# A change to a kernel

A Trainium2 kernel in raw Bass for eight cores. Each change is traced through the code before it is run; then its result is given, and at the end why.

## The inputs

From the reference program:

~~~python
kernel_name = 'mk_seq_postln_d4_jaxref_r8_7d17a3'
~~~

The reference program's inputs, by name, type and shape, before any split over the cores:

~~~text
L0_attn_x: float32 [16, 256, 128]
L0_attn_Wq: float32 [128, 128]
L0_attn_bq: float32 [128]
L0_attn_Wdown: float32 [128, 32]
L0_attn_bdown: float32 [32]
L0_attn_Wup: float32 [32, 256]
L0_attn_bup: float32 [256]
L0_attn_Wout: float32 [128, 128]
L0_attn_bout: float32 [128]
L0_ffn_wg1: float32 [128, 32]
L0_ffn_bg1: float32 [32]
L0_ffn_wg2: float32 [32, 8]
L0_ffn_w_in: float32 [8, 128, 256]
L0_ffn_w_out: float32 [8, 256, 128]
L1_attn_w_down_q: float32 [64, 128]
L1_attn_w_down_kv: float32 [64, 128]
L1_attn_w_up_q: float32 [1024, 64]
L1_attn_w_up_k: float32 [1024, 64]
L1_attn_w_up_v: float32 [1024, 64]
L1_attn_w_out: float32 [128, 1024]
L1_attn_ln_scale: float32 [128]
L1_attn_ln_bias: float32 [128]
L1_ffn_g_shared: float32 [128]
L1_ffn_W1_s: float32 [2, 128, 512]
L1_ffn_b1_s: float32 [2, 512]
L1_ffn_W2_s: float32 [2, 512, 128]
L1_ffn_b2_s: float32 [2, 128]
L1_ffn_g_routed: float32 [128]
L1_ffn_W1_r: float32 [8, 128, 512]
L1_ffn_b1_r: float32 [8, 512]
L1_ffn_W2_r: float32 [8, 512, 128]
L1_ffn_b2_r: float32 [8, 128]
L1_ffn_centroids: float32 [128, 8]
L2_attn_in_proj_w: float32 [512, 128]
L2_attn_conv_w: float32 [256, 4]
L2_attn_conv_b: float32 [256]
L2_attn_x_proj_w: float32 [40, 256]
L2_attn_dt_proj_w: float32 [256, 8]
L2_attn_dt_proj_b: float32 [256]
L2_attn_A_log: float32 [256, 16]
L2_attn_D: float32 [256]
L2_attn_out_proj_w: float32 [128, 256]
L2_ffn_shared_w1: float32 [512, 128]
L2_ffn_shared_w2: float32 [128, 512]
L2_ffn_experts_w1: float32 [8, 512, 128]
L2_ffn_experts_w2: float32 [8, 128, 512]
L2_ffn_gate_w: float32 [8, 128]
L3_attn_Wq: float32 [128, 128]
L3_attn_bq: float32 [128]
L3_attn_Wk: float32 [128, 128]
L3_attn_bk: float32 [128]
L3_attn_Wv: float32 [128, 128]
L3_attn_bv: float32 [128]
L3_attn_Wo: float32 [128, 128]
L3_attn_bo: float32 [128]
L3_ffn_w_gate: float32 [352, 128]
L3_ffn_w_up: float32 [352, 128]
L3_ffn_w_down: float32 [128, 352]
~~~

## The kernel

This version passes the check below. Parts that the changes do not touch are left out, as marked.

~~~python
from collections import namedtuple
from contextlib import ExitStack
import concourse.bass as bass
from concourse import mybir
F32, F32R, BF16 = mybir.dt.float32, mybir.dt.float32r, mybir.dt.bfloat16
ALU = mybir.AluOpType
ACT = mybir.ActivationFunctionType
AX = mybir.AxisListType
P = 128
NCORES = 8
SEQS, T, D = 16, 256, 128
S = SEQS // NCORES
NTOK = S * T
KC = T // P
NTILE = NTOK // P
# ... lines 16 to 21 left out
class Room(ExitStack):
# ... lines 23 to 25 left out
    def __call__(self, name, shape, dt=F32):
        return self.enter_context(self.nc.sbuf_tensor(f"{self.tag}_{name}", shape, dt, side=self.side))
class Chain:
    def __init__(self, eng, sem):
        self.eng, self.sem, self.k = eng, sem, 0
    def __call__(self, ins):
        self.k += 1
        ins.then_inc(self.sem, 1)
# ... lines 34 to 38 left out
class Tail:
# ... lines 40 to 42 left out
        self.cols = slice(s * T, (s + 1) * T)
        def sem(name):
            return prog.semaphore(f"{room.tag}_{name}{s}")
# ... lines 46 to 70 left out
    def act(self, act):
        act.wait_ge(self.xt_ps, 1)
        act.activation(self.prog.XH[:, self.cols], self.turn_ps, ACT.Copy).then_inc(self.xh_kept, 1)
# ... lines 74 to 120 left out
class Program:
    def __init__(self, nc, ins, out):
        self.nc, self.ins, self.out = nc, ins, out
        self.group_sems = []
    def build(self):
        nc = self.nc
        with ExitStack() as c:
# ... lines 128 to 130 left out
            self.idF = c.enter_context(nc.sbuf_tensor("idF", [P, P], F32))
            self.id2 = c.enter_context(nc.sbuf_tensor("id2", [P, P], F32))
            self.mhalf = c.enter_context(nc.sbuf_tensor("mhalf", [P, 8], F32))
            self.still = c.enter_context(nc.sbuf_tensor("still", [P, T], BF16))
# ... lines 135 to 202 left out
    def norm_stats(self, link, y, st, mv, ve, n, eps):
        v = self.nc.vector
        for t in range(n):
            ins = v.bn_stats(st[:, t, :], y[:, t, :])
# ... lines 207 to 209 left out
        for t in range(n):
            ins = v.bn_aggr(mv[:, t, :], st[:, t, :])
# ... lines 212 to 214 left out
    def load_x(self, first):
# ... lines 216 to 220 left out
        def sync(sp):
            sp.dma_start(xt_in, I["xt"]).then_inc(xt_loaded, 16)
            first.sync(sp)
            sp.dma_start(self.idF[:], I["ident"]).then_inc(self.ident_loaded, 16)
# ... lines 225 to 231 left out
        def scalar(act):
            first.scalar(act, 0)
            act.wait_ge(xt_loaded, 16)
            act.activation(self.XH[:], xt_in, ACT.Copy).then_inc(self.x_high, 1)
# ... lines 236 to 242 left out
    def head_attention(self, sb):
        nc, I, ps = self.nc, self.ins, self.ps
        H, DH, DL = 16, 8, 32
        SCALE = 1.0 / float(DH) ** 0.5
        def sem(name):
            return self.semaphore("a0_" + name)
# ... lines 249 to 267 left out
        def setup_scalar(act, part):
            if part == 0:
                act.dma_start(w_in[:], I["a0_w"]).then_inc(w_loaded, 16)
            else:
                act.wait_ge(up_loaded, 16)
                act.activation(uh[:], up_in[:], ACT.Copy).then_inc(up_high, 1)
# ... lines 274 to 283 left out
        def main(load):
# ... lines 285 to 292 left out
            bA, bB, bC, bD = ([ps[4 * s + n] for s in range(S)] for n in range(4))
# ... lines 294 to 318 left out
            def gpsimd(pool, ahead):
                load.gpsimd(pool)
                for s in range(S):
                    for k in range(2):
                        pool.wait_ge(products[s], k + 1)
                        pool.tensor_tensor(qkv[s][:, k, :], rope_t[s][:, 2 * k, :], rope_t[s][:, 2 * k + 1, :],
                                           ALU.add).then_inc(qk_done[s], 1)
# ... lines 326 to 334 left out
            def scalar(act, ahead):
                load.scalar(act)
                act.wait_ge(tables_loaded, TABLES)
                for s in range(S):
                    act.wait_ge(lat_ps[s], 1)
                    act.activation(lat_h[s][:], bB[s][0:DL, 0:T], ACT.Identity, bias=vec[0:DL, 2:3]).then_inc(lat_half[s], 1)
                for s in range(S):
                    for t in range(KC):
# ... lines 343 to 346 left out
                        act.activation(key_view(n), tok[n][:, D:2 * D].rearrange("p (g d) -> p g d", g=H),
                                       ACT.Copy).then_inc(tok_kept, 1)
                for s in range(S):
                    act.wait_ge(v_ps[s], 1)
                    act.activation(qkv[s][:, 2, :], bB[s][:, T:2 * T], ACT.Identity, bias=vec[:, 5:6]).then_inc(v_done[s], 1)
                ahead(act, slice(0, 1))
                for n in SHIFTED:
                    act.wait_ge(shifted, at(SHIFTED, n))
                    act.activation(pe_[:, n, :, :], s_[:, n, :, :], ACT.Exp, scale=SCALE).then_inc(exp_done, 1)
                    if n == SHIFTED[-2]:
                        ahead(act, slice(1, None))
                for s in range(S):
                    act.wait_ge(ont_ps[s], 1)
                    act.activation(ot[s][:], bB[s][:, 0:T], ACT.Copy).then_inc(ont_kept[s], 1)
                for s in range(S):
                    tail[s].act(act)
            def tensor(pe, ahead):
# ... lines 364 to 369 left out
                def latents():
# ... lines 371 to 379 left out
                    for s in range(S):
                        nc.tensor.matmul(bB[s][0:DL, 0:T], down_h, x_parts(s)[1], start=False, stop=True).then_inc(lat_ps[s], 1)
# ... lines 382 to 384 left out
                def raised(s, r, out):
                    cols = slice(r * D, (r + 1) * D)
                    return mm3(nc, out, uh[:, cols], ul[:, cols], lat_h[s][:], lat_l[s][:])
                def keys(s):
                    pe.wait_ge(lat_split[s], 1)
                    raised(s, 0, bC[s][:, 0:T])
                    raised(s, 1, bC[s][:, T:2 * T]).then_inc(k_ps[s], 1)
# ... lines 392 to 447 left out
                for s in range(S):
                    raised(s, 2, bB[s][:, T:2 * T]).then_inc(v_ps[s], 1)
# ... lines 450 to 464 left out
            def vector(dve, ahead):
# ... lines 466 to 470 left out
                for s in range(S):
                    dve.wait_ge(lat_half[s], 1)
                    v.scalar_tensor_tensor(lat_l[s][:], bB[s][0:DL, 0:T], vec[0:DL, 2:3], lat_h[s][:].bitcast(F32),
                                           ALU.add, ALU.subtract).then_inc(lat_split[s], 1)
                def rope(s, k):
# ... lines 476 to 479 left out
                    v.scalar_tensor_tensor(rope_t[s][:, 2 * k + 1, :], bank[s][:, T:2 * T], vec[:, 3 * k + 1:3 * k + 2],
                                           sin, ALU.add, ALU.mult).then_inc(products[s], 1)
# ... lines 482 to 507 left out
                def pv_products(n):
                    dve.wait_ge(exp_done, at(SHIFTED, n))
                    v.tensor_reduce(den[:, n, :], pe_[:, n, :, :], AX.X, ALU.add).then_inc(dchain, 1)
# ... lines 511 to 517 left out
                    else:
# ... lines 519 to 521 left out
                        v.tensor_reduce(out_view(n), prod[:, n, :].rearrange("p (h d g) -> p h d g", h=H, d=DH), AX.X,
                                        ALU.add).then_inc(dchain, 1)
# ... lines 524 to 561 left out
    def mixture(self, sb, router, act_fn, n_shared, ht, rms=False, biases=False, turned=True,
                high_by="scalar"):
        nc, I, ps, tag = self.nc, self.ins, self.ps, sb.tag
        NR = 8
# ... lines 566 to 568 left out
        NB = NTOK
# ... lines 570 to 576 left out
        GK = 32
# ... lines 578 to 580 left out
        def sem(name):
            return self.semaphore(f"{tag}_{name}")
        wr_in, wrh, wrl = sb("wr_in", [P, R]), sb("wrh", [P, R], F32R), sb("wrl", [P, R], F32R)
        rank = sb("rank", [P, NR])
        sel = sb("sel", [2 * GK, NR * P], F32R)
# ... lines 586 to 608 left out
        def setup_scalar(act):
            for e in range(EARLY):
                act.wait_ge(first_loaded[e], 16)
                act.activation(w_h[:, e, :], w_in[:, e, :], ACT.Copy).then_inc(first_high, 1)
# ... lines 613 to 615 left out
            act.activation(wrh[:], wr_in[:], ACT.Copy).then_inc(wr_high, 1)
# ... lines 617 to 622 left out
        def setup_gpsimd(pool):
            pool.dma_start(sel[:], I[f"{tag}_sel"]).then_inc(sel_loaded, 16)
# ... lines 625 to 638 left out
        def main():
# ... lines 640 to 646 left out
            if rms:
                st, mv, ve, rs, xn = (sb("st", [P, NTILE, 6]), sb("mv", [P, NTILE, 2]), sb("ve", [P, NTILE]),
                                      sb("rs", [P, NTILE]), sb("xn", [P, NTILE, D]))
                RH, RL = sb("RH", [P, 2, NB], F32R), sb("RL", [P, 2, NB], F32R)
# ... lines 651 to 688 left out
            def gpsimd(pool, ahead):
# ... lines 690 to 693 left out
                if rms:
                    pool.wait_ge(sse, 1)
                    pool.tensor_tensor(rs[:], ve[:], self.mhalf[:, 0:NTILE], ALU.pow).then_inc(rrs, 1)
                for e in range(NE):
# ... lines 698 to 700 left out
                    if acc_count(r) > 1 and 0 <= r < NR - 1:
                        pool.wait_ge(o_read, r + 1)
                        pool.wait_ge(acc_done, acc_count(r) - 1)
                        pool.tensor_tensor(acc[:], acc[:], tmp[:, r % 2, :], ALU.add).then_inc(acc_done, 1)
# ... lines 705 to 709 left out
            def scalar(act, ahead):
                def split(e):
# ... lines 712 to 715 left out
                    act.activation(w_h[:, e % WR, :], w_in[:, e % RAW, :], ACT.Copy).then_inc(w_high, 1)
# ... lines 717 to 719 left out
                def score():
                    act.wait_ge(shifted, 1)
                    act.activation(te[:], ta[:], ACT.Sigmoid if router == "sigmoid" else ACT.Exp).then_inc(exp_done, 1)
                if router != "mlp":
                    score()
                if rms:
                    act.wait_ge(rnt_ps, 1)
                    for g in range(2):
                        act.activation(RH[:, g, :], ps[bG][:], ACT.Copy, scale=gains[:, g:g + 1]).then_inc(rh_done, 1)
                for k in range(NU):
# ... lines 730 to 737 left out
                    if rounded_by_scalar(k):
# ... lines 739 to 741 left out
                        act.activation(hh[:, k % HR, :], hidden, ACT.Copy).then_inc(h_high_act, 1)
                    if k == GT:
                        act.wait_ge(gt_ps, 1)
                        act.activation(gst[:], ps[bR][0:2 * GK, :], ACT.Copy).then_inc(gt_high, 1)
                    for r in range(NR):
                        if gate_at(r) == k:
# ... lines 748 to 750 left out
                            act.activation(gsb[:, r % GB, :], ps[bG][:], ACT.Copy).then_inc(gbc_kept, 1)
# ... lines 752 to 754 left out
                    if n_shared and k == n_shared * ht + LAG - 1:
# ... lines 756 to 759 left out
                        act.activation(acc[:], ps[bO[0]][:], ACT.Copy).then_inc(acc_done, 1)
# ... lines 761 to 763 left out
            def tensor(pe, ahead):
# ... lines 765 to 795 left out
                def gate(r):
# ... lines 797 to 802 left out
                    nc.tensor.matmul(ps[bG][:], sel[:, r * P:(r + 1) * P], gst[:], start=True, stop=True).then_inc(gbc_ps, 1)
# ... lines 804 to 853 left out
                def turn_out(s, src, stop):
                    for t in range(KC):
                        cols = slice(s * T + t * P, s * T + (t + 1) * P)
# ... lines 857 to 869 left out
            def vector(dve, ahead):
# ... lines 871 to 916 left out
                def gated(r):
# ... lines 918 to 923 left out
                    if r == NR - 1:
                        for s in range(S):
                            cols = slice(s * T, (s + 1) * T)
                            v.tensor_tensor(out[:, cols], src[:, cols], gsb[:, r % GB, cols], ALU.mult).then_inc(last_gated, 1)
# ... lines 928 to 940 left out
                if rms:
                    link(self.norm_stats(link, self.X, st, mv, ve[:], NTILE, 1.1920929e-07))
                    link(v.tensor_tensor(st[:, :, 0], mv[:, :, 0], mv[:, :, 0], ALU.mult))
                    v.tensor_tensor(ve[:], ve[:], st[:, :, 0], ALU.add).then_inc(sse, 1)
# ... lines 945 to 994 left out
    def latent_attention(self, sb):
        nc, I, ps = self.nc, self.ins, self.ps
# ... lines 997 to 1011 left out
        def sem(name):
            return self.semaphore("a1_" + name)
# ... lines 1014 to 1017 left out
        sel_in, sel = sb("sel_in", [P, 2 * P]), sb("sel", [P, 2 * P], F32R)
# ... lines 1019 to 1027 left out
        def setup_scalar(act):
            for n in range(NUP):
                act.wait_ge(up_loaded[n], 16)
                act.activation(UH[:, n, :], up_in[:, n, :], ACT.Copy).then_inc(up_high, 1)
            act.wait_ge(loaded, 80)
            act.activation(wdh[:], wd_in[:], ACT.Copy).then_inc(wd_high, 1)
# ... lines 1034 to 1047 left out
        def main():
# ... lines 1049 to 1051 left out
            RT, NP = 4, 6
# ... lines 1053 to 1108 left out
            def gpsimd(pool, ahead):
                pool.wait_ge(ve_done, 1)
                pool.tensor_tensor(rs[:], ve[:], self.mhalf[:, 0:NTILE], ALU.pow).then_inc(rs_done, 1)
                for c in range(STEPS):
                    for r in range(2) if c < NG else ():
                        m = 2 * c + r
                        pool.wait_ge(rt_done, m + 1)
                        if m >= RT:
                            pool.wait_ge((qlow_done, klow_done)[r], (m - RT) // 2 + 1)
                            if r:
                                pool.wait_ge(hi_done, m - RT + 1)
                        pool.tensor_tensor(qk[:, m % RT, :], rt[:, m % RT, 0:T], rt[:, m % RT, T:2 * T], ALU.add).then_inc(add_done, 1)
# ... lines 1121 to 1137 left out
            def scalar(act, ahead):
                for i in range(S):
                    act.wait_ge(hf_done, i + 1)
                    act.activation(hh[:, i * T:(i + 1) * T], hf[:, i * T:(i + 1) * T], ACT.Copy).then_inc(hh_done, 1)
                for i in range(S):
                    act.wait_ge(c_ps, i + 1)
                    act.activation(C[:, :, i * T:(i + 1) * T], ps[bLAT[i]][:].rearrange("p (r t) -> p r t", r=2),
                                   ACT.Copy).then_inc(ch_done, 1)
                def exp(n):
# ... lines 1147 to 1149 left out
                    act.activation(pt[:, n % NP, :], ps[bST[n % 2]][:], ACT.Exp, scale=SCALE).then_inc(exp_done, 1)
                def high(g, r):
# ... lines 1152 to 1155 left out
                    act.activation((QH, KH)[r][:, g % RQK, :], qk[:, m % RT, :], ACT.Copy).then_inc(hi_done, 1)
                def turned(w):
# ... lines 1158 to 1162 left out
                    act.activation(ot[:, j:j + 2, :], ps[bOT[w]][:].rearrange("p (j t) -> p j t", j=2),
                                   ACT.Copy).then_inc(ot_kept, 1)
                for c in range(STEPS):
# ... lines 1166 to 1174 left out
                    if batch_at(c) is not None:
# ... lines 1176 to 1179 left out
                        act.activation(nm[:, b % 2, :], ps[bM][:, 0:T], ACT.Copy).then_inc(nm_kept, 1)
                    for i, k, half in values_at(c):
                        act.wait_ge(v_ps, values_before(i, k, half) + 1)
                        if i:
                            act.wait_ge(pv_done, (half + 1) * H // 2)
                        bank = bMISC if i else bPV[k]
                        act.activation(va[:, k, half * 8:(half + 1) * 8, 0:DH], ps[bank][:].rearrange("p (h d) -> p h d", d=DH),
                                       ACT.Copy).then_inc(v_kept, 1)
# ... lines 1188 to 1202 left out
            def tensor(pe, ahead):
# ... lines 1204 to 1210 left out
                for i in range(S):
                    pe.wait_ge(hl_done, i + 1)
                    cols = slice(i * T, (i + 1) * T)
# ... lines 1214 to 1217 left out
                def project(g, r):
# ... lines 1219 to 1223 left out
                    cols, col = slice(i * T, (i + 1) * T), slice(j * P, (j + 1) * P)
                    for sw in range(2):
                        out = ps[bQK[r]][:, sw * T:(sw + 1) * T]
                        nc.tensor.matmul(out, UH[:, 2 * r + sw, col], C[:, r, cols], start=True, stop=False)
                        m = nc.tensor.matmul(out, UL[:, 2 * r + sw, col], C[:, r, cols], start=False, stop=True)
                    m.then_inc(qk_ps, 1)
                def values(i, k, half):
                    if i:
                        pe.wait_ge(v_kept, values_before(i, k, half))
                        pe.wait_ge(ot_kept, issued["turns"])
                    elif half:
# ... lines 1235 to 1239 left out
                    t, col = slice(i * T + k * P, i * T + (k + 1) * P), slice(half * 512, (half + 1) * 512)
# ... lines 1241 to 1255 left out
                def turn_maxima(b):
                    pe.wait_ge(max_done, HPB * (b + 1))
                    for t in range(KC):
                        m = nc.tensor.transpose(ps[bM][:, t * P:(t + 1) * P], negm[:, b % 2, t, :], self.idF[:])
                    m.then_inc(nm_ps, 1)
                def scores(g):
# ... lines 1262 to 1267 left out
                    for u, rows in enumerate(HEAD_ROWS):
                        nc.tensor.matmul(ps[bST[u]][:].rearrange("p (k t) -> p k t", k=KC), sel[rows, g % 2 * P:(g % 2 + 1) * P],
                                         nm[rows, b % 2, :].unsqueeze(1).broadcast_to([P // 2, KC, T]), start=True, stop=False)
                    for k in range(KC):
                        kt, cols = slice(k * P, (k + 1) * P), slice(k * T, (k + 1) * T)
                        for kk, qq in ((KH, QH), (KL, QH), (KH, QL)):
                            last = k == KC - 1 and qq is QL
                            for u, rows in enumerate(HEAD_ROWS):
                                m = nc.tensor.matmul(ps[bST[u]][:, cols], kk[rows, j, kt], qq[rows, j, :], start=False, stop=last)
# ... lines 1277 to 1291 left out
                def turn_heads(w):
# ... lines 1293 to 1296 left out
                    elif w == LAST_TURNS[0]:
# ... lines 1298 to 1303 left out
                    for e in range(2):
                        j = 2 * w % NJ + e
                        for t in range(KC):
                            m = nc.tensor.transpose(ps[bOT[w]][:, e * T + t * P:e * T + (t + 1) * P],
                                                    o[:, t, 2 * j:2 * j + 2, :].rearrange("p h d -> p (h d)"), self.idF[:])
# ... lines 1309 to 1323 left out
                for c in range(STEPS):
# ... lines 1325 to 1347 left out
                    for i, k, half in values_at(c):
                        values(i, k, half)
# ... lines 1350 to 1364 left out
            def vector(dve, ahead):
                v = nc.vector
                link = Chain(dve, chain)
                self.norm_stats(link, self.X, st, mv, ve[:], NTILE, LN_EPS).then_inc(ve_done, 1)
                dve.wait_ge(rs_done, 1)
                for t in range(NTILE):
# ... lines 1371 to 1373 left out
                for i in range(S):
                    cols = slice(i * T, (i + 1) * T)
                    v.tensor_scalar(hf[:, cols], ps[bPRE][:, cols], ln[:, 0:1], ln[:, 1:2], ALU.mult, ALU.add).then_inc(hf_done, 1)
                for i in range(S):
                    cols = slice(i * T, (i + 1) * T)
                    dve.wait_ge(hh_done, i + 1)
                    v.tensor_tensor(hl[:, cols], hf[:, cols], hh[:, cols].bitcast(F32), ALU.subtract).then_inc(hl_done, 1)
                for i in range(S):
                    cols = slice(i * T, (i + 1) * T)
                    dve.wait_ge(ch_done, i + 1)
                    for r, rows in enumerate(LO_ROWS):
                        m = v.tensor_tensor(C[rows, r, cols], ps[bLAT[i]][rows, r * T:(r + 1) * T],
                                            C[rows, r, cols].bitcast(F32), ALU.subtract)
                    m.then_inc(cl_done, 1)
                def product(g, r):
                    m = 2 * g + r
                    dve.wait_ge(qk_ps, m + 1)
                    if m >= RT:
                        dve.wait_ge(add_done, m - RT + 1)
                    v.tensor_tensor(rt[:, m % RT, :], ps[bQK[r]][:], cs[:], ALU.mult).then_inc(rt_done, 1)
                def q_low(g):
                    dve.wait_ge(hi_done, 2 * g + 1)
                    v.tensor_tensor(QL[:, g % RQK, :], qk[:, 2 * g % RT, :], QH[:, g % RQK, :].bitcast(F32),
# ... lines 1397 to 1403 left out
                def normalise(g):
                    i, j = divmod(g, NJ)
# ... lines 1406 to 1416 left out
                def quantise(n):
                    k, part = divmod(n, PIECES)
                    def scaled(ins):
                        ins.then_inc(fw_scale, 1)
# ... lines 1421 to 1462 left out
                tail[1].dve_stats(dve, link)
                tail[1].dve_norm(dve)
                tail[1].dve_low(dve)
            return Engines(sync, gpsimd, scalar, tensor, vector)
        return setup, main
    def selective_scan(self, sb):
        nc, I, ps = self.nc, self.ins, self.ps
# ... lines 1470 to 1476 stand in the diff
        w_in, wh, wl = sb("w_in", [P, 4 * P]), sb("wh", [P, 4 * P], F32R), sb("wl", [P, 4 * P], F32R)
        xp_w, dt_w, out_w = sb("xp_w", [P, NCH, P]), sb("dt_w", [P, NCH * P]), sb("out_w", [P, NCH, D])
        sel = sb("sel", [64, 2 * NST * P], F32R)
        cw, cvec, a_log, am = sb("cw", [P, NCH, KCONV]), sb("cvec", [P, NCH, 3]), sb("a_log", [P, NCH, NST]), sb("a", [P, NCH, NST])
        w_loaded, loaded, sel_loaded, w_high = (sem("weights_loaded"), sem("constants_loaded"), sem("selectors_loaded"),
                                                sem("weights_high"))
        loads = ((xp_w, "m2_xp"), (dt_w, "m2_dt"), (out_w, "m2_out"), (cw, "m2_cw"), (cvec, "m2_cvec"), (a_log, "m2_alog"))
# ... lines 1484 to 1487 left out
        def setup_scalar(act):
            act.wait_ge(w_loaded, 16)
            act.activation(wh[:], w_in[:], ACT.Copy).then_inc(w_high, 1)
        def selectors_gpsimd(pool):
            pool.dma_start(sel[:], I["m2_sel"]).then_inc(sel_loaded, 16)
# ... lines 1493 to 1496 left out
            pool.wait_ge(sel_loaded, 16)
        setup = (Engines(setup_sync, setup_gpsimd, setup_scalar, idle, idle),
                 Engines(idle, selectors_gpsimd, idle, idle, idle))
        def main():
            sz, xt, delta, dx, cv = (sb(n, [P, NCH, NB]) for n in ("sz", "xt", "delta", "dx", "cv"))
            bc, bc_hi, dbl = sb("bc", [64, NB], F32R), sb("bc_hi", [64, NB], F32R), sb("dbl", [P, NB])
# ... lines 1503 to 1511 stand in the diff
            dbl_ps, dt_kept, bc_kept, bc_low, dp_ps = (sem("bcdt_ready"), sem("dt_kept"), sem("bc_high"), sem("bc_low"),
                                                       sem("dt_ready"))
            ab_done, en_done, rl_done, lw_done, dx_done = (sem("abs_done"), sem("exp_done"), sem("relu_done"), sem("ln_done"),
                                                           sem("delta_ready"))
            b_ps, c_ps, c_kept = sem("b_broadcast"), sem("c_broadcast"), sem("c_kept")
# ... lines 1517 to 1522 stand in the diff
            def gpsimd(pool, ahead):
                ahead(pool)
                for q in range(NQ):
                    n = q // NCH
                    pool.wait_ge(h_done, q + 1)
                    pool.wait_ge(c_kept, n + 1)
                    if q >= RC:
                        pool.wait_ge(sum_done, q - RC + 1)
                    pool.tensor_tensor(hc[:, q % RC, :], h[:, q % RH, :], cs[:, n % 2, :], ALU.mult).then_inc(hc_done, 1)
                for s in range(S):
                    tail[s].pool(pool)
            def scalar(act, ahead):
                for k in range(NCH):
                    act.wait_ge(xz_ps, NCH + k + 1)
                    act.activation(sz[:, k, :], ps[bZ[k]][:], ACT.Silu).then_inc(sz_done, 1)
                for k in range(NCH):
                    act.wait_ge(conv_done, k + 1)
                    act.activation(xt[:, k, :], cv[:, k, :], ACT.Silu, bias=cvec[:, k, 0:1]).then_inc(xt_done, 1)
                act.wait_ge(dbl_ps, 1)
                act.activation(dbl[DT, :], ps[bDBL][DT, :], ACT.Copy).then_inc(dt_kept, 1)
# ... lines 1543 to 1548 stand in the diff
                    act.activation(ab[:, k, :], ps[bDP[k]][:], ACT.Abs, bias=cvec[:, k, 1:2]).then_inc(ab_done, 1)
                for k in range(NCH):
                    act.wait_ge(ab_done, k + 1)
                    act.activation(en[:, k, :], ab[:, k, :], ACT.Exp, scale=-1.0).then_inc(en_done, 1)
                for k in range(NCH):
                    act.activation(rl[:, k, :], ps[bDP[k]][:], ACT.Relu, bias=cvec[:, k, 1:2]).then_inc(rl_done, 1)
                for k in range(NCH):
                    act.wait_ge(en_done, k + 1)
# ... lines 1557 to 1575 stand in the diff
                for bank, k in ((bX[0], 0), (bX[1], 1), (bZ[0], 2), (bZ[1], 3)):
                    s = slice(k * P, (k + 1) * P)
                    mm3(nc, ps[bank][:], wh[:, s], wl[:, s], self.XH[:], self.XL[:]).then_inc(xz_ps, 1)
                ahead(pe)
                for k in range(NCH):
                    pe.wait_ge(xt_done, k + 1)
                    m = nc.tensor.matmul(ps[bDBL][:], xp_w[:, k, :], xt[:, k, :], start=(k == 0), stop=(k == NCH - 1))
                m.then_inc(dbl_ps, 1)
                pe.wait_ge(dt_kept, 1)
                for k in range(NCH):
# ... lines 1586 to 1608 stand in the diff
                for s in range(S):
                    tail[s].pe_residual()
                for s in range(S):
                    pe.wait_ge(y_done, s + 1)
                    for t in range(KC):
                        for k in range(NCH):
                            m = nc.tensor.matmul(tail[s].out_ps[:, t * P:(t + 1) * P],
# ... lines 1616 to 1618 left out
                self.keep_running(ps[bB[0]], 12)
                for s in range(S):
                    tail[s].pe(pe)
                self.keep_running(ps[bB[0]], 8)
            def vector(dve, ahead):
                v = nc.vector
                link = Chain(dve, chain)
                for k in range(NCH):
# ... lines 1627 to 1629 left out
                    for back in range(1, KCONV):
                        w = cw[:, k, KCONV - 1 - back:KCONV - back]
                        m = v.scalar_tensor_tensor(dst[:, :, back:], src[:, :, 0:T - back], w, dst[:, :, back:], ALU.mult, ALU.add)
# ... lines 1633 to 1636 left out
                dve.wait_ge(bc_kept, 1)
                v.tensor_tensor(bc[32:64, :], ps[bDBL][32:64, :], bc_hi[32:64, :].bitcast(F32), ALU.subtract).then_inc(bc_low, 1)
                for k in range(NCH):
                    dve.wait_ge(en_done, k + 1)
                    v.tensor_scalar(one[:, k, :], en[:, k, :], 1.0, 1.0, ALU.add, ALU.subtract).then_inc(one_done, 1)
                for k in range(NCH):
                    dve.wait_ge(rl_done, k + 1)
                    v.tensor_tensor(rl[:, k, :], rl[:, k, :], en[:, k, :], ALU.add).then_inc(sp_step, 1)
# ... lines 1645 to 1648 left out
                for k in range(NCH):
                    dve.wait_ge(lw_done, k + 1)
                    dve.wait_ge(sp_step, NCH + k + 1)
                    v.tensor_tensor(delta[:, k, :], rl[:, k, :], lw[:, k, :], ALU.add).then_inc(delta_done, 1)
                for k in range(NCH):
                    dve.wait_ge(delta_done, k + 1)
                    v.tensor_tensor(dx[:, k, :], delta[:, k, :], xt[:, k, :], ALU.mult).then_inc(dx_done, 1)
                    if k == 0:
# ... lines 1657 to 1681 stand in the diff
                    for k in range(NCH):
                        m = v.scalar_tensor_tensor(y[:, k, cols], xt[:, k, cols], cvec[:, k, 2:3], ps[bY[k]][:, cols],
                                                   ALU.mult, ALU.add)
                    link(m)
                    v.tensor_tensor(y[:, :, cols], y[:, :, cols], sz[:, :, cols], ALU.mult).then_inc(y_done, 1)
                for s in range(S):
                    tail[s].dve_stats(dve, link)
# ... lines 1689 to 1694 left out
    def window_attention(self, sb):
        nc, I, ps = self.nc, self.ins, self.ps
# ... lines 1697 to 1700 left out
        def sem(name):
            return self.semaphore("a3_" + name)
# ... lines 1703 to 1716 left out
        def setup_scalar(act):
            act.wait_ge(w_loaded, 16)
            act.activation(wh[:], w_in[:], ACT.Copy).then_inc(w_high, 1)
# ... lines 1720 to 1726 left out
        def main():
# ... lines 1728 to 1731 left out
            bA, bB, bC, bD = [ps[0], ps[4]], [ps[1], ps[5]], [ps[2], ps[6]], [ps[3], ps[7]]
            tail = [Tail(self, sb, s, bB[s][:, T:2 * T], None) for s in range(S)]
# ... lines 1734 to 1756 left out
            def scalar(act, ahead):
# ... lines 1758 to 1761 left out
                for s in range(S):
                    act.wait_ge(v_ps[s], 1)
                    act.activation(vp[s][:, W - 1:], bB[s][:, 0:T], ACT.Identity, bias=vec[:, 2:3]).then_inc(v_kept[s], 1)
                ahead(act)
                for s in range(S):
                    act.wait_ge(shifted[s], 1)
                    act.activation(e[s][:], e[s][:], ACT.Exp, scale=SCALE).then_inc(exp_done[s], 1)
            def tensor(pe, ahead):
# ... lines 1770 to 1773 left out
                for s in range(S):
                    xh, xl = self.XH[:, s * T:(s + 1) * T], self.XL[:, s * T:(s + 1) * T]
                    mm3(nc, bB[s][:, 0:T], wh[:, 2 * D:], wl[:, 2 * D:], xh, xl).then_inc(v_ps[s], 1)
                for s in range(S):
                    pe.wait_ge(prod_done[s], 1)
                    nc.tensor.matmul(bC[s][:], heads[:], prod[s][:, 0:2, :].rearrange("p j t -> p (j t)"), start=True, stop=True)
# ... lines 1780 to 1783 left out
                for s in range(S):
                    pe.wait_ge(den_done[s], 1)
                    for t in range(KC):
                        mm = nc.tensor.matmul(bD[s][:, t * H:(t + 1) * H], den[s][:, t * P:(t + 1) * P], self.idF[:, 0:P:DH],
                                              start=True, stop=True)
                    mm.then_inc(dent_ps[s], 1)
                for s in range(S):
                    pe.wait_ge(rec_done[s], 1)
                    for t in range(KC):
                        mm = nc.tensor.matmul(bD[s][:, T + t * P:T + (t + 1) * P],
                                              recw[s][:, t, :, :].rearrange("p h d -> p (h d)"), self.idF[:],
# ... lines 1795 to 1799 left out
                for s in range(S):
                    pe.wait_ge(on_done[s], 1)
                    for t in range(KC):
                        mm = nc.tensor.matmul(bB[s][:, T + t * P:T + (t + 1) * P], on[s][:, t * P:(t + 1) * P], wo[:],
                                              start=False, stop=(t == KC - 1))
                    mm.then_inc(tail[s].y_ps, 1)
            def vector(dve, ahead):
# ... lines 1807 to 1812 left out
                for s in range(S):
                    dve.wait_ge(s_ps[s], 1)
                    v.memset(bC[s][:, T:T + 1], PAST)
                    link(v.memset(bA[s][:, 0:2], PAST))
                    link(v.tensor_reduce(m[s][:], bC[s][:].rearrange("p (j t) -> p t j", j=2), AX.X, ALU.max))
                    link(v.tensor_tensor(m[s][:], m[s][:], bA[s][:, 0:T], ALU.max))
                    v.tensor_tensor(e[s][:, 0:2, :], bC[s][:].rearrange("p (j t) -> p j t", j=2),
                                    m[s][:].unsqueeze(1).broadcast_to([P, 2, T]), ALU.subtract)
                    v.tensor_tensor(e[s][:, 2, :], bA[s][:, 0:T], m[s][:], ALU.subtract).then_inc(shifted[s], 1)
                for s in range(S):
                    dve.wait_ge(exp_done[s], 1)
                    v.tensor_reduce(den[s][:], e[s][:].rearrange("p j t -> p t j"), AX.X, ALU.add).then_inc(den_done[s], 1)
# ... lines 1825 to 1832 left out
                for s in range(S):
                    dve.wait_ge(pv0_done[s], 1)
                    dve.wait_ge(pv_done[s], 1)
                    v.tensor_reduce(o[s][:], pv[s][:].rearrange("p j t -> p t j"), AX.X, ALU.add).then_inc(o_done[s], 1)
# ... lines 1837 to 1847 left out
    def fp4_mlp(self, sb):
        nc, I, ps = self.nc, self.ins, self.ps
        NCH = WIDE // P
# ... lines 1851 to 1853 left out
        def sem(name):
            return self.semaphore("f3_" + name)
# ... lines 1856 to 1858 left out
        def turn_weights():
            turned, kept = sem("weightsT_ready"), sem("weightsT_kept")
            banks = ps[7], ps[3], ps[7]
            def scalar(act):
                for k, (dst, bank) in enumerate(zip((wg[:], wu[:], wd[:].rearrange("p c d -> p (c d)")), banks)):
                    act.wait_ge(turned, k + 1)
                    act.activation(dst, bank[:, 0:NIP], ACT.Copy).then_inc(kept, 1)
            def tensor(pe):
                for k, bank in enumerate(banks):
                    if bank in banks[:k]:
                        pe.wait_ge(kept, banks.index(bank) + 1)
                    for j in range(NCH):
                        m = nc.tensor.transpose(bank[:, j * P:(j + 1) * P],
                                                self.wq[:, (k * NCH + j) * P:(k * NCH + j + 1) * P], self.idF[:])
                    m.then_inc(turned, 1)
                pe.wait_ge(kept, 2)
            return Engines(idle, idle, scalar, tensor, idle)
        def main():
# ... lines 1877 to 1885 left out
            xqt_ps, xqt_kept, gu_ps, silu_done, h_done = (both(sem, "xqT_ready"), both(sem, "xqT_kept"), both(sem, "gate_up_ready"),
                                                         both(sem, "silu_done"), both(sem, "h_done"))
# ... lines 1888 to 1906 left out
            def scalar(act, ahead):
                for s in range(S):
                    fp4[s].act_sign(act, self.X[:, s * KC:(s + 1) * KC, :].rearrange("p c d -> p (c d)"), NX, sign_done[s])
                def input_turned(s):
                    act.wait_ge(xqt_ps[s], 1)
                    act.activation(xqt[s][:], bank[s][0][:, 0:T], ACT.Copy).then_inc(xqt_kept[s], 1)
# ... lines 1913 to 1915 left out
                input_turned(0)
                silu(0, 0)
                input_turned(1)
# ... lines 1919 to 1921 left out
                for s in range(S):
                    act.wait_ge(ss_done[s], 1)
                    act.wait_ge(h_done[s], 1)
                    fp4[s].act_sign(act, h[s][:], NH, sign_done[s])
                for s in range(S):
                    act.wait_ge(hqt_ps[s], 1)
                    act.activation(hqt[s][:, 0:2, :], bank[s][0][:].rearrange("p (c t) -> p c t", c=2), ACT.Copy)
                    act.activation(hqt[s][:, 2, :], bank[s][1][:, 0:T], ACT.Copy).then_inc(hqt_kept[s], 1)
            def tensor(pe, ahead):
# ... lines 1931 to 1948 left out
                for s in range(S):
                    pe.wait_ge(h_done[s], 1)
# ... lines 1951 to 1964 left out
            def vector(dve, ahead):
                v = nc.vector
                link = Chain(dve, chain)
                def scaled(s, n):
                    def done(ins):
                        ins.then_inc(scale_done[s], 1)
# ... lines 1971 to 1982 left out
                for s in range(S):
# ... lines 1984 to 1986 left out
                    m.then_inc(h_done[s], 1)
                for s in range(S):
                    dve.wait_ge(h_done[s], 1)
# ... lines 1990 to 2003 left out
def layout_weights(inp):
# ... lines 2005 to 2034 left out
    for tag, shared in (("f0", 0), ("f1", 2), ("f2", 1)):
        a[tag + "_rank"] = np.broadcast_to(np.arange(8, 0, -1).astype(np.float32), (P, 8))
        sel = np.zeros((2, 32, 8, P), np.float32)
# ... lines 2038 to 2064 left out
    sel = np.zeros((P, 2, P), np.float32)
# ... lines 2066 to 2076 left out
    sel = np.zeros((64, 32, P), np.float32)
    for n in range(32):
        sel[n, n] = sel[32 + n, n] = 1
# ... lines 2080 to 2093 left out
def kernel(**inputs):
# ... lines 2095 to 2101 left out
    ins = {k[3:]: nc.dram_tensor(k, v.shape, mybir.dt.from_np(v.dtype), kind="ExternalInput").ap()
# ... lines 2103 to 2107 left out
~~~

## The check

Each version is built for the chip and then run in the instruction-level simulator with its race detector on. The run must end, and the outputs must be finite and agree with the reference within bounds. A version can fail by a data race, a semaphore race, a deadlock, NaN or inf, wrong values, a read of memory that it has not written, or a refusal by the build. The simulator fills memory that was never written with NaN and refuses most reads of bytes that still belong to an earlier tile. The race detector takes semaphore waits and drains, with what follows from them, as order. Queue order serves between TensorE's matmuls and transposes, except in the row-tile case below; on another engine it does not order a compute instruction's write after an earlier compute instruction's read, whatever the distance. It also counts as data races, when nothing orders them, two engines on one PSUM bank and 32-partition quadrant, reads included; two matmuls from different row tiles of one tiling mode into one bank and quadrant; and two Pool instructions in which different Q7 cores both read or both write the same 16 partitions, the cores being counted from each operand's start partition. A wait on an engine's compute instruction covers its earlier compute instructions. Most reads of SBUF or PSUM bytes last written under another tensor's name are refused, padding included.

## Change 1, to the kernel above

~~~diff
--- before.py
+++ after.py
@@ -1470,7 +1470,8 @@
         NST, KCONV, NCH = 16, 4, 2
         NB = NTOK
         NQ = NST * NCH
-        RA, RD, RH, RC = 2, 3, 4, 3
+        RA, RD, RH, RC, RT = 2, 3, 4, 3, 2
+        BY_VECTOR = (0, 1, 4, 7, 10, 13)
         DT = slice(64, 96)
         def sem(name):
             return self.semaphore("m2_" + name)
@@ -1503,9 +1504,14 @@
             ab, en, rl, one, lw = (sb(n, [P, NCH, NB]) for n in ("abs", "en", "relu", "one", "log"))
             dbu, h, hc, cs = (sb(n, [P, k, NB]) for n, k in (("dbu", RD), ("h", RH), ("hc", RC), ("cs", 2)))
             y = sb("gated", [P, NCH, NB])
+            dxt, bt = sb("dx_turned", [P, NTILE, NCH * P]), sb("b_turned", [P, NTILE, NST])
+            turned = sb("input_turned", [P, RT, NTILE, NCH * P])
+            dAs = sb("decay", [P, RA, NB])
             bX, bZ, bDBL, bDP, bB, bC, bY = (4, 7), (5, 6), 0, (4, 7), (0, 1), (2, 3), (5, 6)
             tail = [Tail(self, sb, s, ps[bank][:, 0:T], ps[bank][:, T:2 * T]) for s, bank in zip(range(S), (7, 4))]
             dA = [ps[bank][:] for bank in bDP]
+            def decay(q):
+                return dA[q % RA] if q // NCH in BY_VECTOR else dAs[:, q % RA, :]
             def after_first(t):
                 return t.rearrange("p (s t) -> p s t", s=S)[:, :, 1:]
             xz_ps, sz_done, conv_done, xt_done = sem("xz_ready"), sem("z_silu"), sem("conv_done"), sem("x_silu")
@@ -1517,6 +1523,14 @@
             dA_done, dbu_done, h_done, hc_done, sum_done = (sem("decay_ready"), sem("input_ready"), sem("state_ready"),
                                                            sem("readout_ready"), sem("readout_summed"))
             one_done, sp_step, delta_done = sem("one_plus_exp"), sem("softplus_step"), sem("softplus_done")
+            bt_ps, bt_kept, dxt_ps, dxt_kept = sem("bT_ready"), sem("bT_kept"), sem("dxT_ready"), sem("dxT_kept")
+            turned_done, input_ps = sem("turned_input_ready"), sem("input_back")
+            def vector_steps(n):
+                return sum(m in BY_VECTOR for m in range(n))
+            def scalar_steps(n):
+                return n - vector_steps(n)
+            def bank_users(b, n):
+                return [m for m in range(n) if m not in BY_VECTOR or b == 0]
             y_done, chain, a_exp, a_neg = sem("gated_ready"), sem("dve_chain"), sem("a_exp"), sem("a_negated")
             def sync(sp, ahead):
                 ahead(sp)
@@ -1543,6 +1557,8 @@
                 act.activation(bc[0:32, :], ps[bDBL][0:32, :], ACT.Copy)
                 act.activation(bc_hi[32:64, :], ps[bDBL][32:64, :], ACT.Copy).then_inc(bc_kept, 1)
                 act.activation(am[:, 0, :], a_log[:, 0, :], ACT.Exp)
+                act.wait_ge(bt_ps, 1)
+                act.activation(bt[:], ps[bC[1]][:, 0:NTILE * NST].rearrange("p (t n) -> p t n", t=NTILE), ACT.Copy).then_inc(bt_kept, 1)
                 ahead(act)
                 for k in range(NCH):
                     act.wait_ge(dp_ps, k + 1)
@@ -1557,19 +1573,36 @@
                     act.activation(lw[:, k, :], en[:, k, :], ACT.Ln, bias=1.0).then_inc(lw_done, 1)
                 act.activation(am[:, 1, :], a_log[:, 1, :], ACT.Exp).then_inc(a_exp, 1)
                 act.wait_ge(a_neg, 1)
+                def turned_inputs(n, tiles):
+                    m = scalar_steps(n)
+                    if m >= RT:
+                        act.wait_ge(input_ps, NCH * (m - RT + 1))
+                    for t in tiles:
+                        ins = act.activation(turned[:, m % RT, t, :], dxt[:, t, :], ACT.Copy, scale=bt[:, t, n:n + 1])
+                    if tiles[-1] == NTILE - 1:
+                        ins.then_inc(turned_done, 1)
                 for q in range(NQ):
                     n, k = divmod(q, NCH)
                     if q < NCH:
                         act.wait_ge(dx_done, k + 1)
                     if q >= RA:
                         act.wait_ge(h_done, q - RA + 1)
-                    act.activation(after_first(dA[q % RA]), after_first(delta[:, k, :]), ACT.Exp,
+                    act.activation(after_first(decay(q)), after_first(delta[:, k, :]), ACT.Exp,
                                    scale=am[:, k, n:n + 1]).then_inc(dA_done, 1)
                     if k == 0:
                         act.wait_ge(c_ps, n + 1)
                         if n >= 2:
                             act.wait_ge(hc_done, 2 * n - 2)
                         act.activation(cs[:, n % 2, :], ps[bC[n % 2]][:], ACT.Copy).then_inc(c_kept, 1)
+                    if q < NCH:
+                        act.wait_ge(dxt_ps, k + 1)
+                        act.activation(dxt[:, k * KC:(k + 1) * KC, :], ps[bY[k]][:].rearrange("p (t d) -> p t d", t=KC),
+                                       ACT.Copy).then_inc(dxt_kept, 1)
+                        if k == NCH - 1:
+                            act.wait_ge(dxt_kept, NCH)
+                            turned_inputs(2, range(NTILE))
+                    if n >= 1 and n + 2 < NST and n + 2 not in BY_VECTOR:
+                        turned_inputs(n + 2, range(k * KC, (k + 1) * KC))
                 for s in range(S):
                     tail[s].act(act)
             def tensor(pe, ahead):
@@ -1586,23 +1619,57 @@
                     nc.tensor.matmul(ps[bDP[k]][:], dt_w[DT, k * P:(k + 1) * P], dbl[DT, :], start=True,
                                      stop=True).then_inc(dp_ps, 1)
                 pe.wait_ge(bc_low, 1)
-                def broadcast(n):
-                    if n >= 2:
-                        pe.wait_ge(dbu_done, 2 * n - 2)
-                    elif n == 1:
+                for t in range(NTILE):
+                    m = nc.tensor.matmul(ps[bC[1]][:, t * NST:(t + 1) * NST], bc[:, t * P:(t + 1) * P], sel[:, 0:NST * P:P],
+                                         start=True, stop=True)
+                m.then_inc(bt_ps, 1)
+                def bank_free(b, n):
+                    users = bank_users(b, n)
+                    if users and users[-1] in BY_VECTOR:
+                        pe.wait_ge(dbu_done, NCH * (vector_steps(users[-1]) + 1))
+                    elif users:
+                        pe.wait_ge(h_done, NCH * users[-1] + b + 1)
+                def turn_back(n, k):
+                    m = scalar_steps(n)
+                    if k == 0:
+                        pe.wait_ge(turned_done, m + 1)
+                    bank_free(k, n)
+                    for t in range(NTILE):
+                        ins = nc.tensor.transpose(ps[bB[k]][:, t * P:(t + 1) * P], turned[:, m % RT, t, k * P:(k + 1) * P], self.idF[:])
+                    ins.then_inc(input_ps, 1)
+                def broadcast_b(n):
+                    if n == 0:
                         pe.wait_ge(bc_kept, 1)
-                    nc.tensor.matmul(ps[bB[n % 2]][:], sel[:, n * P:(n + 1) * P], bc[:], start=True, stop=True).then_inc(b_ps, 1)
+                    bank_free(0, n)
+                    nc.tensor.matmul(ps[bB[0]][:], sel[:, n * P:(n + 1) * P], bc[:], start=True, stop=True).then_inc(b_ps, 1)
+                def broadcast_c(n):
+                    if n == 1:
+                        pe.wait_ge(bt_kept, 1)
                     if n >= 2:
                         pe.wait_ge(c_kept, n - 1)
                     nc.tensor.matmul(ps[bC[n % 2]][:], sel[:, (NST + n) * P:(NST + n + 1) * P], bc[:], start=True,
                                      stop=True).then_inc(c_ps, 1)
-                broadcast(0)
-                broadcast(1)
+                broadcast_b(0)
+                broadcast_c(0)
+                broadcast_c(1)
                 pe.wait_ge(sz_done, NCH)
+                for half in range(NCH):
+                    for k in range(NCH):
+                        pe.wait_ge(dx_done, k + 1)
+                        for t in range(KC):
+                            cols = slice((half * KC + t) * P, (half * KC + t + 1) * P)
+                            m = nc.tensor.transpose(ps[bY[half]][:, (t * NCH + k) * P:(t * NCH + k + 1) * P], dx[:, k, cols], self.idF[:])
+                    m.then_inc(dxt_ps, 1)
                 for q in range(NQ):
                     n, k = divmod(q, NCH)
                     if k == 0 and n + 2 < NST:
-                        broadcast(n + 2)
+                        broadcast_c(n + 2)
+                    if n + 1 < NST and n + 1 not in BY_VECTOR:
+                        turn_back(n + 1, k)
+                    if n + 1 in BY_VECTOR and k == 0:
+                        broadcast_b(n + 1)
+                    if q < NCH:
+                        pe.wait_ge(dxt_kept, k + 1)
                     pe.wait_ge(hc_done, q + 1)
                     nc.tensor.matmul(ps[bY[k]][:], self.idF[:], hc[:, q % RC, :], start=(n == 0),
                                      stop=(n == NST - 1)).then_inc(sum_done, 1)
@@ -1657,25 +1724,30 @@
                         dve.wait_ge(rl_done, NCH)
                         for bank in dA:
                             v.memset(bank[:, 0:NB:T], 0.0)
+                        v.memset(dAs[:, :, 0:NB:T], 0.0)
                         dve.wait_ge(a_exp, 1)
                         v.tensor_scalar(am[:], am[:], -1.0, None, ALU.mult).then_inc(a_neg, 1)
                 def inputs(q):
                     n, k = divmod(q, NCH)
                     if q < NCH:
                         dve.wait_ge(dx_done, k + 1)
-                    dve.wait_ge(b_ps, n + 1)
+                    dve.wait_ge(b_ps, vector_steps(n) + 1)
                     if q >= RD:
                         dve.wait_ge(h_done, q - RD + 1)
-                    v.tensor_tensor(dbu[:, q % RD, :], dx[:, k, :], ps[bB[n % 2]][:], ALU.mult).then_inc(dbu_done, 1)
-                inputs(0)
+                    v.tensor_tensor(dbu[:, q % RD, :], dx[:, k, :], ps[bB[0]][:], ALU.mult).then_inc(dbu_done, 1)
                 for q in range(NQ):
-                    if q + 1 < NQ:
+                    n, k = divmod(q, NCH)
+                    if n in BY_VECTOR and k == 0:
+                        inputs(q)
                         inputs(q + 1)
-                    dve.wait_ge(dbu_done, q + 1)
+                    if n in BY_VECTOR:
+                        dve.wait_ge(dbu_done, NCH * vector_steps(n) + k + 1)
+                    else:
+                        dve.wait_ge(input_ps, NCH * scalar_steps(n) + k + 1)
                     dve.wait_ge(dA_done, q + 1)
                     if q >= RH:
                         dve.wait_ge(hc_done, q - RH + 1)
-                    v.tensor_tensor_scan(h[:, q % RH, :], dA[q % RA], dbu[:, q % RD, :], 0.0, ALU.mult, ALU.add).then_inc(h_done, 1)
+                    v.tensor_tensor_scan(h[:, q % RH, :], decay(q), dbu[:, q % RD, :] if n in BY_VECTOR else ps[bB[k]][:], 0.0, ALU.mult, ALU.add).then_inc(h_done, 1)
                 dve.wait_ge(sum_done, NQ)
                 for s in range(S):
                     cols = slice(s * T, (s + 1) * T)
~~~

### Trace

1. The hunks, in the diff's order.
- Constants: `RT = 2` and `BY_VECTOR = (0, 1, 4, 7, 10, 13)`. Steps 2, 3, 5, 6, 8, 9, 11, 12, 14, 15 become scalar steps.
- Buffers: `dxt` [128,4,256], `bt` [128,4,16], `turned` [128,2,4,256] and `dAs` [128,2,512], all F32, and `decay(q)`, which picks PSUM bank 4/7 or `dAs`.
- Six semaphores, and the helpers `vector_steps`, `scalar_steps`, `bank_users`.
- ACT setup: copies bank 3 to `bt` before `ahead(act)`.
- ACT loop: exp goes to `decay(q)`; copies banks 5/6 to `dxt`; writes `turned` slots.
- PE: B-turning matmuls into bank 3, transposes of `dx` into banks 5/6, `turn_back` into banks 0/1, separate B and C broadcasts.
- DVE: memset of `dAs`, `inputs` only for vector steps, scan from `dbu` or from PSUM.

2. B turned. `lhsT = bc[:, t*P:(t+1)*P]` is [64,128] and `sel[:, 0:NST*P:P]` is [64,16], both F32R. Since `sel[n, n] = sel[32 + n, n] = 1`, column n*128 sums row n and row 32+n, so the result is B at [token, n], high plus low part. The four `start=True` matmuls use disjoint columns and none accumulates, so a cleared bit harms nothing (the Trainium skill's PSUM page: only bits are cleared, not data). PE waits on `bc_low`, which follows the DVE wait on `bc_kept`, so both halves of `bc` are there. ACT reads after `bt_ps`; `broadcast_c(1)` rewrites bank 3 after `pe.wait_ge(bt_kept, 1)`. Closed.

3. Can the new ACT wait for `bt_ps` close a cycle? It needs `bc_low`, so DVE past its convolutions and `bc_kept`, and PE past the `dp` matmuls, which need `dt_kept`. ACT signals both before the wait. PE's `ahead(pe)` lies before `dbl_ps`, which ACT already awaited before `ahead(act)`, so that pair gains nothing. On DVE, lines 1633 to 1636 are left out. A vector ahead part there that waited on ACT's ahead part would make a cycle. The printed setup of this layer has `idle` for vector, and other printed vector bodies start without calling `ahead`; the printed lines show no cycle, but this remains open.

4. Input turned. For half 0, PE writes bank 5 columns `(t*2+k)*128` from tiles 0, 1 of both channel chunks; half 1 uses bank 6 and tiles 2, 3. ACT's `"p (t d) -> p t d"` with d=256 puts them in `dxt[:, 0:2]` and `dxt[:, 2:4]`. Banks 5/6 were read by Silu, and PE waits `sz_done` 2 first. The sums restart those banks only after `pe.wait_ge(dxt_kept, k + 1)`. ACT at q=0 waits `dxt_ps` 1, hence `dx_done` 2; DVE reaches it because `a_exp` comes before ACT's loop. Closed.

5. ACT reads its own `dxt` and `bt`. Queue order would not be enough for a read after a write. `act.wait_ge(dxt_kept, NCH)` precedes `turned_inputs(2, ...)`, and a wait on an ACT instruction covers earlier ones, so `bt` is covered although ACT never waits for `bt_kept`. `scale=bt[:, t, n:n+1]` is a [128,1] SBUF pointer, legal on ACT.

6. Slots of `turned`. n=2: m=0, n=3: m=1, n=5: m=2 waits `input_ps` 2, n=6: m=3 waits 4, n=15: m=9 waits 16. PE makes two increments per scalar step in that order, so 16 means steps up to n=12 are done. `turned_done` rises only at tile 3: `range(0,2)[-1]` is 1 and `range(2,4)[-1]` is 3. `turn_back(n, 0)` waits m+1, and the last ACT write covers the others. Closed.

7. Banks 0 and 1.
- `broadcast_b(1)`: users [0], `dbu_done` 2.
- `turn_back(2,0)`: users [0,1], `dbu_done` 4. `turn_back(2,1)`: none; bank 1 has no earlier user in this layer's shown code.
- `turn_back(3,0)`: `h_done` 5, the scan q=4; `turn_back(3,1)`: `h_done` 6.
- `broadcast_b(4)`: last user 3, `h_done` 7.
- `turn_back(5,0)`: `dbu_done` 6; `turn_back(5,1)`: last user 3, `h_done` 8.
- `turn_back(14,0)`: `dbu_done` 12; `turn_back(14,1)`: last user 12, `h_done` 26.
Each value matches the last reader, so no PE write meets a DVE read. Before the first broadcast, bank 0 as `bDBL` was read by ACT and DVE, covered by `bc_low` and `bc_kept`.

8. DVE counts. n=4: `b_ps` wait is 3, after broadcasts 0, 1, 4. `inputs(8)` and `inputs(9)` are the 5th and 6th increments, and the scan waits 5 and 6. For n=5 the wait is `input_ps` 5 and 6, after steps 2 and 3 gave 4. `dbu` slot q%3: `inputs(q+1)` waits `h_done` q-1, which scan q-2 has already given. No wait exceeds what earlier work supplies.

9. Does the loop lock up? PE at q=2n may wait `h_done` 2n+1. That scan needs `turn_back(n,0)` from PE q=2n-2 and `dA_done` 2n+1. ACT at q=2n waits `h_done` 2n-1 and `c_ps` n+1, issued two steps before. The `turned` data for n+1 were made by ACT at q=2n-1. At q=2, PE needs `turned_done` 1 from ACT q=1 and `dbu_done` 4 from DVE. At q=30 and 31 nothing is turned, and only the sums remain. No cycle.

10. `decay`. `v.memset(dAs[:, :, 0:NB:T], 0.0)` precedes the `a_neg` increment on DVE and ACT waits `a_neg`, so the zeros at columns 0 and 256 are ordered; exp fills the rest of each row. First use q=4 waits `h_done` 3. Reuse at distance 2 waits the scan of q-2. Returning to PSUM at q=8 keeps the zeros from the old memset.

11. Operands. The Trainium skill's PSUM page allows a VectorE instruction one PSUM tensor input. Vector steps take `dA` from PSUM and `dbu` from SBUF; scalar steps take `dAs` from SBUF and the bank from PSUM. Each has one. All start at partition 0. Transposes use F32 data with `idF`, and 512 columns fill one bank.

12. Values. `turned[t-tile, token, d]` is dx times B, and `turn_back` takes columns `k*P:(k+1)*P` into bank columns `t*P`, giving [channel, token] as before. The F32 route loses little.

13. Tail: `keep_running(ps[bB[0]], 12)` follows `hc_done` 32, so scan 30's read of bank 0 is done. SBUF grows by 4096+256+8192+4096 = 16640 bytes per partition; the total cannot be formed from the printed lines.

14. The riskiest access is `turn_back` overwriting banks 0/1; `pe.wait_ge(h_done, NCH * users[-1] + b + 1)` and the `dbu_done` branch close it. Open are the hidden DVE lines in step 3 and the space. The forecast is a pass.

Verdict before the run: it passes the check (chance of passing: 77 in 100).

### Result

The version passed the check. It also gave the right result on a Trainium2 chip.

## Why change 1 passed

A near version deadlocked:

~~~text
DeadlockException: Deadlock detected!
simulate(): machine quiescent with 10 timeline(s) still parked — deadlock:
  Core 0: PE waits for DVE, DVE waits for PE.
  Core 0: PE is stuck at I-4415 (Matmult, kernel.py:1645): m2_state_ready (Sem141) is 6 and must be >= 7. DVE I-4729 (TensorScalarPtr, kernel.py:1747) would add 1, but comes 1 instruction after I-4728, where DVE is stuck; 25 more instructions would add to it.
  Core 0: DVE is stuck at I-4728 (EventSemaphore, just before kernel.py:1747): m2_input_back (Sem152) is 2 and must be >= 3. PE I-4423 (Matmult, kernel.py:1638) would add 1, but comes 6 instructions after I-4415, where PE is stuck; 17 more instructions would add to it.
[cut]
~~~

From that version to this one (the hunks that bear on the fault; 3 others are left out):

~~~diff
--- before.py
+++ after.py
@@ -1638,10 +1638,10 @@
                         ins = nc.tensor.transpose(ps[bB[k]][:, t * P:(t + 1) * P], turned[:, m % RT, t, k * P:(k + 1) * P], self.idF[:])
                     ins.then_inc(input_ps, 1)
-                def broadcast(n):
-                    if n in BY_VECTOR:
-                        if n == 0:
-                            pe.wait_ge(bc_kept, 1)
-                        bank_free(n % 2, n)
-                        nc.tensor.matmul(ps[bB[n % 2]][:], sel[:, n * P:(n + 1) * P], bc[:], start=True, stop=True).then_inc(b_ps, 1)
+                def broadcast_b(n):
+                    if n == 0:
+                        pe.wait_ge(bc_kept, 1)
+                    bank_free(0, n)
+                    nc.tensor.matmul(ps[bB[0]][:], sel[:, n * P:(n + 1) * P], bc[:], start=True, stop=True).then_inc(b_ps, 1)
+                def broadcast_c(n):
                     if n == 1:
                         pe.wait_ge(bt_kept, 1)
@@ -1663,7 +1664,9 @@
                     n, k = divmod(q, NCH)
                     if k == 0 and n + 2 < NST:
-                        broadcast(n + 2)
+                        broadcast_c(n + 2)
                     if n + 1 < NST and n + 1 not in BY_VECTOR:
                         turn_back(n + 1, k)
+                    if n + 1 in BY_VECTOR and k == 0:
+                        broadcast_b(n + 1)
                     if q < NCH:
                         pe.wait_ge(dxt_kept, k + 1)
~~~

The easiest place to break is the order on PE of a B broadcast and the transposes that feed the scan it waits for. In the near version `broadcast(n + 2)` ran at q=4, n=2. For n=4, `bank_free(n % 2, n)` finds last user 3 of bank 0 and waits `h_done` 2*3+0+1 = 7. That count is scan q=6, which waits `input_ps` 2*1+0+1 = 3, and `turn_back(3, 0)` stands later in the same PE trip. The message names the pair: PE I-4415 has `m2_state_ready` 6 and needs 7, DVE I-4728 has `m2_input_back` 2 and needs 3, and I-4423, which would supply it, comes 6 instructions behind I-4415.

The passing version issues B one step ahead: `if n + 1 in BY_VECTOR and k == 0:` / `broadcast_b(n + 1)`. `broadcast_b(4)` then stands at q=6, with the same wait of 7, after `turn_back(3, 0)` at q=4 and `turn_back(3, 1)` at q=5. Only C is still issued two steps ahead, and it needs just `c_kept`.

The deciding rule, from code and message: a PE wait holds all later PE work, so its producer must not need that work.

The trace in hindsight. The forecast was right. Step 9 decided it: PE at q=2n may wait `h_done` 2n+1, and that scan needs `turn_back(n, 0)` from q=2n-2. With n=3 this is exactly `broadcast_b(4)`, wait 7 at q=6. Step 7's counts recount correctly (2, 4, 5, 6, 7, 6, 8, 12, 26), as do step 6's (2, 4, 16), step 8's and step 13's 16640 bytes.



Step 3 rested on left-out DVE lines and step 13 left the space total open; the pass settles both, and step 12's judgement that the F32 route loses little. Step 14 named the bank overwrite as the riskiest access; the near version failed instead on the issue order that step 9 had closed.

To carry over. When a prefetch on an in-order queue gains a wait for a buffer's last reader, trace whether that reader needs an instruction issued later on the same queue. Recheck the prefetch distance whenever the buffer's users change.
